# A change to a kernel

A Trainium2 kernel in raw Bass. Each change is traced through the code before it is run; then its result is given, and at the end why.

## The reference

~~~python
import numpy as np
import jax
import jax.numpy as jnp
def _softmax(x, axis=-1):
    return jax.nn.softmax(x, axis=axis)
def _gelu(x):
    return jax.nn.gelu(x, approximate=True)
def _silu(x):
    return jax.nn.silu(x)
def _sigmoid(x):
    return jax.nn.sigmoid(x)
def _layernorm(x, axis=-1, eps=1e-5):
    m = jnp.mean(x, axis=axis, keepdims=True)
    v = jnp.var(x, axis=axis, keepdims=True)
    return (x - m) / jnp.sqrt(v + eps)
def _scatter_add(tgt, idx, src, axis=0):
    return tgt.at[idx].add(src)
def _segment_sum(src, seg, n):
    return jax.ops.segment_sum(src, seg, n)
kernel_name = 'mk_conv_preact_d2_conv_nchw32_ba6612'
def setup_inputs(seed: int = 0):
    np.random.seed(seed)
    _w = jnp.asarray
    def _rec_inputs():
        import jax
        import jax.numpy as jnp
        _gk = jax.random.key(seed)
        x = -0.0001546 + 1 * jax.random.normal(jax.random.fold_in(_gk, 1), (8, 32, 512, 512), jnp.float32)
        return x
    x = _rec_inputs()
    def _L0_conv_setup():
        import jax, jax.numpy as jnp
        import numpy as np
        from jax import lax
        S_X = 0.05
        S_W = 0.01
        S_OUT = 0.1
        QMIN, QMAX = (-128.0, 127.0)
        N, C_IN, H, W = (16, 32, 512, 512)
        C_OUT, KH, KW = (32, 3, 3)
        def _quantize(v, scale):
            return jnp.clip(jnp.round(v / scale), QMIN, QMAX)
        key = jax.random.key(seed)
        kx, kw, kb = jax.random.split(key, 3)
        x = jax.random.normal(kx, (N, C_IN, H, W), dtype=jnp.float32)
        weight = jax.random.normal(kw, (C_OUT, C_IN, KH, KW), dtype=jnp.float32) * 0.02
        bias = jax.random.normal(kb, (C_OUT,), dtype=jnp.float32) * 0.1
        return {'x': x, 'weight': weight, 'bias': bias}
    _L0_conv_all = _L0_conv_setup()
    _L0_conv_in = {k: v for k, v in _L0_conv_all.items() if k in ('weight', 'bias', )}
    del _L0_conv_all
    def _L1_conv_setup():
        import jax, jax.numpy as jnp
        import numpy as np
        K = 5
        def _adaptive_pool_matrix(size: int, k: int) -> jnp.ndarray:
            P = np.zeros((k, size), np.float32)
            for i in range(k):
                s = i * size // k
                e = -(-(i + 1) * size // k)
                P[i, s:e] = 1.0 / (e - s)
            return jnp.asarray(P)
        key = jax.random.key(seed)
        k1, k2, k3 = jax.random.split(key, 3)
        B, Cin, Cout, H, W = (8, 32, 32, 256, 256)
        x = jax.random.normal(k1, (B, Cin, H, W), jnp.float32)
        conv_w = jax.random.normal(k2, (Cout, Cin), jnp.float32) * (1.0 / np.sqrt(Cin))
        conv_b = jax.random.normal(k3, (Cout,), jnp.float32) * 0.01
        return {'x': x, 'conv_w': conv_w, 'conv_b': conv_b}
    _L1_conv_all = _L1_conv_setup()
    _L1_conv_in = {k: v for k, v in _L1_conv_all.items() if k in ('conv_w', 'conv_b', )}
    del _L1_conv_all
    return {
        "x": x,
        "L0_conv_weight": _L0_conv_in["weight"],
        "L0_conv_bias": _L0_conv_in["bias"],
        "L1_conv_conv_w": _L1_conv_in["conv_w"],
        "L1_conv_conv_b": _L1_conv_in["conv_b"],
    }
def reference(x, L0_conv_weight, L0_conv_bias, L1_conv_conv_w, L1_conv_conv_b):
    import jax
    import jax.numpy as jnp
    def _L0_conv_ref(x, weight, bias):
        import jax, jax.numpy as jnp
        import numpy as np
        from jax import lax
        S_X = 0.05
        S_W = 0.01
        S_OUT = 0.1
        QMIN, QMAX = (-128.0, 127.0)
        N, C_IN, H, W = (16, 32, 512, 512)
        C_OUT, KH, KW = (32, 3, 3)
        def _quantize(v, scale):
            return jnp.clip(jnp.round(v / scale), QMIN, QMAX)
        x_q = _quantize(x, S_X)
        w_q = _quantize(weight, S_W)
        acc = lax.conv_general_dilated(x_q, w_q, window_strides=(1, 1), padding=((1, 1), (1, 1)), rhs_dilation=(1, 1), dimension_numbers=('NCHW', 'OIHW', 'NCHW'))
        out_fp = acc * (S_X * S_W) + bias[None, :, None, None]
        out_q = jnp.clip(jnp.round(out_fp / S_OUT), QMIN, QMAX)
        return out_q * S_OUT
    def _L1_conv_ref(x, conv_w, conv_b):
        import jax, jax.numpy as jnp
        import numpy as np
        K = 5
        def _adaptive_pool_matrix(size: int, k: int) -> jnp.ndarray:
            P = np.zeros((k, size), np.float32)
            for i in range(k):
                s = i * size // k
                e = -(-(i + 1) * size // k)
                P[i, s:e] = 1.0 / (e - s)
            return jnp.asarray(P)
        B, Cin, H, W = x.shape
        feat = jnp.einsum('bihw,oi->bohw', x, conv_w) + conv_b[None, :, None, None]
        C = feat.shape[1]
        Ph = _adaptive_pool_matrix(H, K)
        Pw = _adaptive_pool_matrix(W, K)
        filt = jnp.einsum('kh,bchw,lw->bckl', Ph, feat, Pw)
        pad = (K - 1) // 2
        if (K - 1) % 2 == 0:
            p = ((pad, pad), (pad, pad))
        else:
            p = ((pad + 1, pad), (pad + 1, pad))
        inp = feat.reshape(1, B * C, H, W)
        w = filt.reshape(B * C, 1, K, K)
        out = jax.lax.conv_general_dilated(inp, w, window_strides=(1, 1), padding=p, dimension_numbers=('NCHW', 'OIHW', 'NCHW'), feature_group_count=B * C)
        return out.reshape(B, C, H, W)
    def _gn(v, G=16, eps=1e-5):
        B_, C_, H_, W_ = v.shape
        g = v.reshape(B_, G, C_ // G, H_, W_)
        m = jnp.mean(g, axis=(2, 3, 4), keepdims=True)
        s = jnp.var(g, axis=(2, 3, 4), keepdims=True)
        return ((g - m) / jnp.sqrt(s + eps)).reshape(v.shape)
    def _ln_c(v, eps=1e-6):
        m = jnp.mean(v, axis=1, keepdims=True)
        s = jnp.var(v, axis=1, keepdims=True)
        return (v - m) / jnp.sqrt(s + eps)
    def _ln_t(v, eps=1e-5):
        m = jnp.mean(v, axis=-1, keepdims=True)
        s = jnp.var(v, axis=-1, keepdims=True)
        return (v - m) / jnp.sqrt(s + eps)
    def _to_tokens(v):
        B_, C_, H_, W_ = v.shape
        return v.reshape(B_, C_, H_ * W_).transpose(0, 2, 1)
    def _from_tokens(t, like):
        B_, C_, H_, W_ = like.shape
        return t.transpose(0, 2, 1).reshape(B_, C_, H_, W_)
    x = x + _L0_conv_ref(_gn(x), L0_conv_weight, L0_conv_bias)
    x = x + _L1_conv_ref(_gn(x), L1_conv_conv_w, L1_conv_conv_b)
    return x
_drawn_inputs = setup_inputs
def setup_inputs(seed=0):
    import zlib
    import numpy as np
    out = dict(_drawn_inputs(seed))
    spreads = {}
    factors = {}
    for name, (base, spread) in spreads.items():
        noise = np.random.default_rng([zlib.crc32(name.encode()), seed]).standard_normal(out[name].shape)
        drawn = base * np.exp(spread * noise) if base else spread * noise
        out[name] = jnp.asarray(drawn.astype(out[name].dtype))
    for name, factor in factors.items():
        out[name] = (out[name] * factor).astype(out[name].dtype)
    return out
~~~

## The kernel

This version passes the check below. Parts that the changes do not touch are left out, as marked.

~~~python
from contextlib import ExitStack
import concourse.bass as bass
from concourse import mybir
ALU = mybir.AluOpType
ACT = mybir.ActivationFunctionType
AX = mybir.AxisListType
F32 = mybir.dt.float32
F16 = mybir.dt.float16
BF16 = mybir.dt.bfloat16
I8 = mybir.dt.int8
P = 128
C = 32
H = W = 512
Q = P // C
GROUP = 2
NBINS = 5
S_X, S_W, S_OUT = 0.05, 0.01, 0.1
EPS = 1e-5
JB = 8
B_CHUNKS = H // 4 // JB
X_SLOTS = 8
# ... lines 22 to 25 left out
ROWS_IN, ROWS_OUT = 64, 60
BLOCKS = -(-H // ROWS_OUT)
HW2 = W // 2
FP = HW2 + 2
STEPS = 8
XR_SLOTS = 3
FS = 64.0
def edges(i):
    return i * H // NBINS, -(-(i + 1) * H // NBINS)
SHARED = [edges(i + 1)[0] for i in range(NBINS - 1)]
# ... lines 36 to 60 left out
def weights_and_masks(nc, ctx, k, w0, b0, w1, b1):
    def tmp(name, shape, dt):
        return ctx.enter_context(nc.sbuf_tensor(name, shape, dt))
# ... lines 64 to 69 left out
    chain = ctx.enter_context(nc.semaphore("weights_chain"))
    n_loads = 0
    with nc.Block() as block:
# ... lines 73 to 82 left out
        def _(pool):
# ... lines 84 to 86 left out
            for q in range(Q):
# ... lines 88 to 96 left out
                pool.affine_select(out=m, in_=m, compare_op=ALU.not_equal, fill=1.0, base=-C * q,
                                   pattern=[[0, Q], [-1, C]], channel_multiplier=1).then_inc(pool_chain, 1)
                n += 1
        @block.scalar
        def _(act):
            act.wait_ge(loaded, 16 * (4 * Q + 1))
            act.activation(w0q[:, :, :], w0f[:, :, :], ACT.Identity, scale=1.0 / S_W).then_inc(quantised, 1)
            act.activation(k.q_bias[:, :], k.b0col[:, :], ACT.Identity, scale=1.0 / S_OUT).then_inc(quantised, 1)
# ... lines 105 to 141 left out
class Counted:
    def __init__(self, nc, ctx):
        self.nc, self.ctx, self.made = nc, ctx, []
    def __call__(self, name):
        s = self.ctx.enter_context(self.nc.semaphore(name))
        self.made.append(s)
        return s
    def start(self, eng):
        for s in self.made:
            eng.sem_inc(s, 1)
def wait(eng, semaphore, n):
    eng.wait_ge(semaphore, n + 1)
class GroupStatistics:
    LINKS = 9
    def __init__(self, nc, ctx, k, sem, name, width, ps):
        def tmp(n):
            return ctx.enter_context(nc.sbuf_tensor(f"{name}_{n}", [P, width], F32))
        self.k, self.ps, self.width = k, ps, width
        self.own_mean, self.mean, self.spread, self.root, self.half, self.rstd = (
            tmp(n) for n in ("own_mean", "mean", "spread", "root", "half", "rstd"))
        self.chain, self.given, self.product_done, self.var_ready, self.root_done = (
            sem(f"{name}_{n}") for n in ("chain", "given", "product_done", "var_ready", "root_done"))
    def link(self, dve, t, n, ins):
        ins.then_inc(self.chain, 1)
        wait(dve, self.chain, t * self.LINKS + n)
    def vector_means(self, dve, t, own):
        dve.tensor_copy(self.own_mean[:, :], own[:, :, 0]).then_inc(self.given, 1)
    def vector_spread(self, dve, t, own):
        wait(dve, self.product_done, t * 2 + 1)
# ... lines 171 to 173 left out
        dve.tensor_tensor(self.spread[:, :], self.spread[:, :], own[:, :, 1], ALU.add).then_inc(self.given, 1)
    def vector_variance(self, dve, t):
        wait(dve, self.product_done, t * 2 + 2)
        dve.tensor_scalar(self.spread[:, :], self.ps[:, 1, 0:self.width], EPS, None, ALU.add).then_inc(self.var_ready, 1)
    def vector_rstd(self, dve, t):
        wait(dve, self.root_done, t + 1)
# ... lines 180 to 184 left out
    def tensor(self, pe, t):
        for i, rhs in enumerate((self.own_mean, self.spread)):
            wait(pe, self.given, t * 2 + i + 1)
            pe.matmul(self.ps[:, i, 0:self.width], self.k.same_group[:, :], rhs[:, :], start=True, stop=True).then_inc(self.product_done, 1)
    def scalar(self, act, t):
        wait(act, self.var_ready, t + 1)
        act.activation(self.root[:, :], self.spread[:, :], ACT.Sqrt).then_inc(self.root_done, 1)
def quantised_conv(nc, nb, k, x, x1, own, sums):
    with ExitStack() as ctx:
        def sb(name, shape, dt):
            return ctx.enter_context(nc.sbuf_tensor(name, shape, dt))
        sem = Counted(nc, ctx)
        N = B_CHUNKS
        xt = sb("b_x", [P, X_SLOTS, JB, W], F32)
# ... lines 199 to 212 left out
        ps = ctx.enter_context(nc.psum_tensor("b_ps", [P, 3, 2, 512], F32))
        ps_g = ctx.enter_context(nc.psum_tensor("b_ps_g", [P, 2, 512], F32))
        x_loaded = [sem(f"b_x_loaded{s}") for s in range(X_SLOTS)]
        x1_stored = [ctx.enter_context(nc.semaphore(f"b_x1_stored{s}")) for s in range(X_SLOTS)]
        starter = sb("b_starter", [P, X_SLOTS], F32)
        stream_loaded = [sem(f"b_stream_loaded{s}") for s in range(2)]
        stream_read = [sem(f"b_stream_read{s}") for s in range(2)]
        first_read = sem("b_first_read")
        rounded = sem("b_rounded")
        cast = sem("b_cast")
        conv_done = sem("b_conv_done")
        out_rounded = sem("b_out_rounded")
        added = sem("b_added")
        scales = sem("b_scales")
        padded = sem("b_padded")
        measured = sem("b_measured")
        chain = sem("b_chain")
        all_taken = sem("b_all_taken")
        aggregated = sem("b_aggregated")
        gs = GroupStatistics(nc, ctx, k, sem, "b_gs", 1, ps_g)
# ... lines 233 to 235 left out
        def wait_stored(eng, s, n):
            eng.wait_ge(x1_stored[s], n + 16)
        xv = x.rearrange("b c (n j r) w -> b n r c j w", j=JB, r=4)
        next_x = x[1:nb, :, :, :].rearrange("b c (n j r) w -> b n r c j w", j=JB, r=4)
        x1v = x1.rearrange("b c (n j r) w -> b n r c j w", j=JB, r=4)
        def loads_at(b, n):
            return (b + 1) * (2 * LOAD) + (0 if n < AHEAD else LOAD if n < AHEAD + X_SLOTS else 2 * LOAD)
        def load_chunk(sp, xv, b, n):
            s = n % X_SLOTS
            for r in range(Q):
                sp.dma_start(xt[C * r:C * r + C, s, :, :], xv[b, n, r, :, :, :]).then_inc(x_loaded[s], 16)
# ... lines 247 to 251 left out
        def _(sp):
            sem.start(sp)
            wait(sp, padded, 1)
            for i, n in enumerate([*range(AHEAD, N), *range(AHEAD)]):
                if i >= X_SLOTS:
                    wait(sp, first_read, i - X_SLOTS + 1)
                load_chunk(sp, xv, 0, n)
            def body(b, more):
                for n in range(N + 1):
                    m = n + X_SLOTS - 3
                    if AHEAD <= m < N:
                        wait_stored(sp, m % X_SLOTS, b * (2 * LOAD) + (LOAD if m >= X_SLOTS else 0))
                        load_chunk(sp, xv, b, m)
                    elif more and N <= m < N + AHEAD:
                        wait_stored(sp, m % X_SLOTS, b * (2 * LOAD) + 2 * LOAD)
                        load_chunk(sp, next_x, b, m - N)
                    if more and n < STREAMED:
                        for h in range(2):
                            wait(sp, stream_read[h], b * STREAMED + n)
# ... lines 271 to 273 left out
            wait(sp, first_read, N - AHEAD)
# ... lines 275 to 278 left out
        def _(act):
            wait(act, padded, 1)
            def round_x(b, n):
                if n == 0:
                    wait(act, scales, b + 1)
                wait(act, x_loaded[n % X_SLOTS], loads_at(b, n))
                wait(act, cast, b * N + n)
                act.activation(x8[:, :, :], xt[:, n % X_SLOTS, :, :], ACT.Identity, bias=shift[:, :],
                               scale=scale[:, :]).then_inc(rounded, 1)
            def widen_x(b, n):
                wait(act, rounded, b * N + n + 1)
                wait(act, conv_done, b * (G * N) + max(0, G * (n - XQ_SLOTS + 1) + 1))
                act.activation(xq[:, n % XQ_SLOTS, :, 1:W + 1], x8[:, :, :], ACT.Identity).then_inc(cast, 1)
            def round_out(b, n, i):
                g = G * n + i
                wait(act, conv_done, b * (G * N) + g + 1)
                if i % 2 == 0:
                    wait(act, added, b * (2 * N) + max(0, g // 2 - 1))
                act.activation(q8[:, i // 2, 2 * (i % 2):2 * (i % 2) + 2, :], ps[:, g % 3, :, :], ACT.Identity,
                               bias=k.q_bias[:, :], scale=S_X * S_W / S_OUT).then_inc(out_rounded, 1)
# ... lines 299 to 317 left out
        def _(pe):
            def body(b, more):
                for n in range(N):
                    for i in range(G):
                        g = G * n + i
                        wait(pe, out_rounded, b * (G * N) + max(0, g - 2))
                        if i == 0:
                            wait(pe, cast, b * N + n + 1)
                        if i == G - 1 and n < N - 1:
                            wait(pe, cast, b * N + n + 2)
                        for j in range(2):
# ... lines 329 to 341 left out
                            last = inner(2, False, True)
                        last.then_inc(conv_done, 1)
# ... lines 344 to 350 left out
        def _(dve):
            for s in range(XQ_SLOTS):
                dve.memset(xq[:, s, :, 0:1], 0.0)
                last = dve.memset(xq[:, s, :, W + 1:W + 2], 0.0)
            last.then_inc(padded, 1)
            TAIL = 2 + 2 * NSEG + 1
            def take(tile, n, j0, rows):
                for j in range(rows):
                    last = dve.bn_stats(st_x[:, n * JB + j0 + j, :], tile[:, j, :])
                return last
            def means(t):
                dve.bn_aggr(mv_x[:, 0, :], st_x[:, :, :]).then_inc(aggregated, 1)
                wait(dve, aggregated, t + 1)
                gs.vector_means(dve, t, mv_x)
            def new_scales(t):
                gs.vector_rstd(dve, t)
                gs.link(dve, t, 9, dve.tensor_scalar(scale[:, :], gs.rstd[:, :], 1.0 / S_X, None, ALU.mult))
                dve.scalar_tensor_tensor(shift[:, :], gs.mean[:, :], -1.0, scale[:, :], ALU.mult, ALU.mult).then_inc(scales, 1)
            def body(b, more):
                tail = [0]
                def link(ins):
                    tail[0] += 1
                    ins.then_inc(chain, 1)
                    wait(dve, chain, b * TAIL + tail[0])
                for n in range(N):
                    s = n % X_SLOTS
                    for m in TAKEN[n] if more else ():
                        if m < RESIDENT:
                            wait(dve, x_loaded[m], loads_at(b + 1, m))
                            last = take(xt[:, m, :, :], m, 0, JB)
                        else:
                            for h in range(2):
                                wait(dve, stream_loaded[h], b * (STREAMED * LOAD) + (m - RESIDENT + 1) * LOAD)
                                take(xs[:, h, :, :], m, JB // 2 * h, JB // 2).then_inc(stream_read[h], 1)
                    if more and n == N - 2:
                        last.then_inc(all_taken, 1)
                        wait(dve, all_taken, b + 1)
                        dve.memset(gate[:, :], 0.0)
                        means(b + 1)
                    for h in range(2):
                        g = 2 * n + h
                        wait(dve, out_rounded, b * (G * N) + 2 * g + 2)
                        rows = xt[:, s, 4 * h:4 * h + 4, :]
                        dve.scalar_tensor_tensor(rows, q8[:, h, :, :], S_OUT, rows, ALU.mult, ALU.add).then_inc(added, 1)
# ... lines 395 to 398 left out
                    wait(dve, added, b * (2 * N) + 2 * n + 2)
# ... lines 400 to 405 left out
                    for i in range(0, NBINS - 1, 2):
                        lo, step = SHARED[i], SHARED[i + 1] - SHARED[i]
                        last = dve.tensor_copy(cols[:, i:i + 2, n * JB:(n + 1) * JB],
                                               xt[:, s, :, lo:lo + step + 1:step].rearrange("p j i -> p i j"))
                    last.then_inc(measured, 1)
                    if more and n == N - 2:
                        gs.vector_variance(dve, b + 1)
                wait(dve, measured, b * N + N)
# ... lines 414 to 425 left out
            for i, n in enumerate([*range(AHEAD, N), *range(AHEAD)]):
                wait(dve, x_loaded[n % X_SLOTS], LOAD * (i // X_SLOTS + 1))
                last = take(xt[:, n % X_SLOTS, :, :], n, 0, JB).then_inc(first_read, 1)
            wait(dve, first_read, N)
# ... lines 430 to 437 left out
        def _(pool):
            def body(b):
                for n in range(N):
                    s = n % X_SLOTS
                    wait(pool, measured, b * N + n + 1)
                    for r in range(Q):
                        pool.dma_start(x1v[b, n, r, :, :, :], xt[C * r:C * r + C, s, :, :]).then_inc(x1_stored[s], 16)
# ... lines 445 to 450 left out
def statistics_of_x1(nc, nb, k, own, mean, rstd):
    with ExitStack() as ctx:
        sem = Counted(nc, ctx)
        ps = ctx.enter_context(nc.psum_tensor("s_ps", [P, 2, 512], F32))
        gs = GroupStatistics(nc, ctx, k, sem, "s_gs", nb, ps)
        kept = sem("s_kept")
        block = ctx.enter_context(nc.Block())
        @block.sync
        def _(sp):
            sem.start(sp)
# ... lines 461 to 467 left out
        def _(dve):
# ... lines 469 to 474 left out
            wait(dve, kept, 1)
def filters(nc, nb, k, sums, mean, rstd, table_d, bias_d):
    lots = -(-nb // 4)
    with ExitStack() as ctx:
        def sb(name, shape, dt=F32):
            return ctx.enter_context(nc.sbuf_tensor(name, shape, dt))
        def sem(name):
            return ctx.enter_context(nc.semaphore(name))
# ... lines 483 to 490 left out
        bsplit = sb("f_bsplit", [1, nb, 2, 16, C], F16)
        ps = ctx.enter_context(nc.psum_tensor("f_ps", [P, 3, 512], F32))
        chain, bins_ready, products, scaled, tables_ready, stored = (
            sem(n) for n in ("f_chain", "f_bins_ready", "f_products", "f_scaled", "f_tables_ready", "f_stored"))
        block = ctx.enter_context(nc.Block())
        @block.tensor
        def _(pe):
# ... lines 498 to 501 left out
            for b in range(nb):
                col, lot = C * (b % 4), b // 4
                pe.matmul(ps[col:col + C, 1, 32 * lot:32 * lot + 25], k.w1t[0:C, :], pooled[0:C, b, :], start=True, stop=True)
            for b in range(nb):
                last = pe.matmul(ps[0:1, 2, C * b:C * b + C], mr[0:C, b:b + 1], k.w1t[0:C, :], start=True, stop=True)
            last.then_inc(products, 1)
        @block.vector
        def _(dve):
# ... lines 510 to 515 left out
            for i in range(NBINS):
                link(dve.tensor_copy(rows[:, :, i, :], sums[:, :, 2 * i, :]))
                if i < NBINS - 1:
                    link(dve.scalar_tensor_tensor(rows[:, :, i, :], sums[:, :, 2 * i + 1, :], k.below[:, i:i + 1],
                                                  rows[:, :, i, :], ALU.mult, ALU.add))
                if i > 0:
                    link(dve.scalar_tensor_tensor(rows[:, :, i, :], sums[:, :, 2 * i - 1, :], k.above[:, i - 1:i],
                                                  rows[:, :, i, :], ALU.mult, ALU.add))
            link(dve.tensor_copy(bins[:, :, :, :], rows[:, :, :, 0:NBINS]))
            link(dve.tensor_tensor(bins[:, :, :, 0:NBINS - 1], bins[:, :, :, 0:NBINS - 1], rows[:, :, :, NBINS:], ALU.add))
            dve.tensor_tensor(bins[:, :, :, 1:NBINS], bins[:, :, :, 1:NBINS], rows[:, :, :, NBINS:], ALU.add).then_inc(bins_ready, 1)
            dve.wait_ge(products, 1)
            for b in range(nb):
                link(dve.tensor_tensor(pooled[:, b, :], ps[:, 0, 25 * b:25 * b + 25],
                                       k.bin_weight[:, :, :].rearrange("p i l -> p (i l)"), ALU.mult))
                link(dve.tensor_scalar(pooled[:, b, :], pooled[:, b, :], mean[:, b:b + 1], rstd[:, b:b + 1],
                                       ALU.subtract, ALU.mult))
            dve.tensor_tensor(mr[:, :], mean[:, :], rstd[:, :], ALU.mult).then_inc(scaled, 1)
            dve.wait_ge(products, 2)
            for lot in range(lots):
                n = min(4, nb - 4 * lot) * C
                link(dve.tensor_scalar(fl[0:n, lot, :], ps[0:n, 1, 32 * lot:32 * lot + 25], FS, k.b1col[0:n, :], ALU.mult, ALU.add))
                link(dve.tensor_copy(split[0:n, lot, 0, :], fl[0:n, lot, :]))
                link(dve.tensor_tensor(split[0:n, lot, 1, :], fl[0:n, lot, :], split[0:n, lot, 0, :], ALU.subtract))
                v = split[0:n, lot, :, :].rearrange("p t (k l) -> p t k l", k=NBINS)
                for u in range(NBINS):
                    for p_in in range(2):
                        for p_out in range(2):
                            ds = [d for d in range(3) if 0 <= 2 * (d - 1) + p_in - p_out + 2 < NBINS]
                            l0 = 2 * (ds[0] - 1) + p_in - p_out + 2
                            last = dve.tensor_copy(table[0:n, lot, p_in, :, ds[0]:ds[-1] + 1, p_out, ROWS_IN - NBINS + 1 + u],
                                                   v[:, :, NBINS - 1 - u, l0:l0 + 2 * len(ds) - 1:2])
                link(last)
            for b in range(nb):
                link(dve.tensor_tensor(brow[0:1, b, :], k.b1row[0:1, :], ps[0:1, 2, C * b:C * b + C], ALU.subtract))
            link(dve.tensor_copy(bsplit[0:1, :, 0, 0, :], brow[0:1, :, :]))
            link(dve.tensor_tensor(bsplit[0:1, :, 1, 0, :], brow[0:1, :, :], bsplit[0:1, :, 0, 0, :], ALU.subtract))
            n = 1
            while n < 16:
                for t in range(2):
                    link(dve.tensor_copy(bsplit[0:1, :, t, n:2 * n, :], bsplit[0:1, :, t, 0:n, :]))
                n *= 2
            dve.nop().then_inc(tables_ready, 1)
        @block.sync
        def _(sp):
            sp.wait_ge(tables_ready, 1)
            for lot in range(lots):
                n = min(4, nb - 4 * lot)
                for a in range(2):
                    sp.dma_start(table_d[4 * lot:4 * lot + n, a, :, :, :].rearrange("b o t m -> b o (t m)"),
                                 table[0:n * C, lot, a, :, :, :, :].rearrange("p t d e m -> p (t d e m)")).then_inc(stored, 16)
            sp.dma_start(bias_d.rearrange("(a b) t n -> a (b t n)", a=1),
                         bsplit[0:1, :, :, :, :].rearrange("p b t r o -> p (b t r o)")).then_inc(stored, 16)
            sp.wait_ge(stored, 16 * (2 * lots + 1))
def depthwise(nc, nb, k, x1, rstd, table_d, bias_d, out):
# ... lines 571 to 592 stand in the diff
        N = BLOCKS
        TILES = N * STEPS
        assert TILES % XR_SLOTS == 0
        last_rows = H - ROWS_OUT * (N - 1)
        def valid(i):
            return (2 if i == 0 else 0), min(ROWS_IN, H + 2 - ROWS_OUT * i)
# ... lines 599 to 775 stand in the diff
    table_d = nc.dram_tensor("table_scratch", [nb, 2, C, 2, P * 6], F16).ap()
    bias_d = nc.dram_tensor("bias_scratch", [nb, 2, 512], F16).ap()
    with ExitStack() as ctx:
        def sb(name, shape, dt):
            return ctx.enter_context(nc.sbuf_tensor(name, shape, dt))
        k = Consts()
        k.same_group = sb("same_group", [P, P], F32)
        k.same_channel = sb("same_channel", [P, P], F32)
        k.w0main = sb("w0main", [P, 3, Q, C], BF16)
        k.w0edge = sb("w0edge", [P, 3, C], BF16)
        k.w1t = sb("w1t", [P, C], F32)
        k.wf = sb("w1_diag", [P, Q, C], F32)
        k.wh = sb("w1_high", [P, Q, C], F16)
        k.wl = sb("w1_low", [P, Q, C], F16)
        k.b0col = sb("b0col", [P, 1], F32)
        k.q_bias = sb("q_bias", [P, 1], F32)
        k.b1col = sb("b1col", [P, 1], F32)
        k.b1row = sb("b1row", [1, C], F32)
        k.below = sb("below", [P, NBINS - 1], F32)
        k.above = sb("above", [P, NBINS - 1], F32)
        k.bin_weight = sb("bin_weight", [P, NBINS, NBINS], F32)
        k.inside = sb("inside", [P, 3, 2, ROWS_IN], F16)
        own = sb("own", [P, nb, 2], F32)
        mean = sb("mean", [P, nb], F32)
        rstd = sb("rstd", [P, nb], F32)
        with ExitStack() as tmp:
            weights_and_masks(nc, tmp, k, w0, b0, w1, b1)
        with nc.sbuf_tensor("sums", [P, nb, NSEG, 2 * NBINS - 1], F32) as sums:
            quantised_conv(nc, nb, k, x, x1, own, sums)
            statistics_of_x1(nc, nb, k, own, mean, rstd)
            filters(nc, nb, k, sums, mean, rstd, table_d, bias_d)
        depthwise(nc, nb, k, x1, rstd, table_d, bias_d, out)
_INS = ["x", "L0_conv_weight", "L0_conv_bias", "L1_conv_conv_w", "L1_conv_conv_b"]
_OUTS = [((8, 32, 512, 512), "float32")]
def kernel(**inputs):
    import numpy as _np
    import concourse.bacc as _bacc
    from concourse import mybir as _mybir
    from concourse.bass_utils import run_bass_kernel_spmd as _run
    nc = _bacc.Bacc("TRN2", target_bir_lowering=False, num_devices=1)
    arrays, args = {}, []
    for name in _INS:
        a = _np.ascontiguousarray(inputs[name])
        arrays[f"in_{name}_dram"] = a
        args.append(nc.dram_tensor(f"in_{name}_dram", a.shape, _mybir.dt.from_np(a.dtype), kind="ExternalInput").ap())
    for i, (shape, dtype) in enumerate(_OUTS):
        dt = _mybir.dt.from_np(_np.dtype(dtype))
        args.append(nc.dram_tensor(f"out_{i}_dram", shape, dt, kind="ExternalOutput").ap())
    conv_preact_2(nc, *args)
    r = _run(nc, [arrays], core_ids=[0])
    got = tuple(r.results[0][f"out_{i}_dram"] for i in range(len(_OUTS)))
    return got[0]
~~~

## The check

Each version is built for the chip and then run in the instruction-level simulator with its race detector on. The run must end, and the outputs must be finite and agree with the reference within bounds. A version can fail by a data race, a semaphore race, a deadlock, NaN or inf, wrong values, a read of memory that it has not written, or a refusal by the build. The simulator fills memory that was never written with NaN and refuses most reads of bytes that still belong to an earlier tile. The race detector takes semaphore waits and drains, with what follows from them, as order. Queue order serves between TensorE's matmuls and transposes, except in the row-tile case below; on another engine it does not order a compute instruction's write after an earlier compute instruction's read, whatever the distance. It also counts as data races, when nothing orders them, two engines on one PSUM bank and 32-partition quadrant, reads included; two matmuls from different row tiles of one tiling mode into one bank and quadrant; and two Pool instructions in which different Q7 cores both read or both write the same 16 partitions, the cores being counted from each operand's start partition. A wait on an engine's compute instruction covers its earlier compute instructions. Most reads of SBUF or PSUM bytes last written under another tensor's name are refused, padding included.

## Change 1, to the kernel above

~~~diff
--- before.py
+++ after.py
@@ -571,22 +571,24 @@
     with ExitStack() as ctx:
         def sb(name, shape, dt):
             return ctx.enter_context(nc.sbuf_tensor(name, shape, dt))
-        def sem(name):
-            return ctx.enter_context(nc.semaphore(name))
+        sem = Counted(nc, ctx)
         xt = sb("c_x", [P, ROWS_IN, P], F32)
         z = sb("c_z", [P, 2, 2, 2, ROWS_IN, ROWS_IN // 2], F16)
         feat = sb("c_feat", [P, 2, 2, C, FP], F16)
         tt = sb("c_tt", [P, C, 2, 3, 2 * ROWS_IN], F16)
         xr = sb("c_xr", [P, XR_SLOTS, 4, W], F32)
-        bias = sb("c_bias", [P, 512], F16)
+        bias = sb("c_bias", [P, 2, 512], F16)
         rs = sb("c_rs", [P, 1], F32)
         cps = ctx.enter_context(nc.psum_tensor("c_cps", [P, 2, 8, P], F32))
         tps = ctx.enter_context(nc.psum_tensor("c_tps", [P, 2, 4, HW2], F32))
         x1_loaded, bias_loaded = sem("c_x1_loaded"), sem("c_bias_loaded")
         t_loaded = [sem(f"c_t_loaded{i}") for i in range(4)]
         xr_loaded = [sem(f"c_xr_loaded{i}") for i in range(XR_SLOTS)]
-        stored = [sem(f"c_stored{i}") for i in range(XR_SLOTS)]
-        zero_rows, cleared, rs_ready = sem("c_zero_rows"), sem("c_cleared"), sem("c_rs_ready")
+        stored = [ctx.enter_context(nc.semaphore(f"c_stored{i}")) for i in range(XR_SLOTS)]
+        starter = sb("c_starter", [P, XR_SLOTS], F32)
+        def wait_stored(eng, s, n):
+            eng.wait_ge(stored[s], n + 16)
+        zero_rows, cleared = sem("c_zero_rows"), sem("c_cleared")
         zh_done, zl_done = sem("c_zh_done"), sem("c_zl_done")
         conv_done, fh_done, fl_done = sem("c_conv_done"), sem("c_fh_done"), sem("c_fl_done")
         band_done, summed = sem("c_band_done"), sem("c_summed")
@@ -599,177 +601,210 @@
         def rows_out(i):
             return min(ROWS_OUT, H - ROWS_OUT * i)
         x1v = x1.rearrange("b c h (q w) -> b q c h w", q=Q)
+        assert nb % 2 == 0
+        PAIRS = nb // 2
+        def count(p, e, each, n):
+            return p * (2 * each) + (e * each + n)
+        def own(j):
+            return (0, j) if j < N else (1, 0)
+        def another(p, e):
+            return not (isinstance(p, int) and p == PAIRS - 1 and e == 1)
+        def run(eng, group):
+            group(0, 0, 0, True, False)
+            if PAIRS > 1:
+                with eng.Fori(0, PAIRS - 1) as p:
+                    for e in range(2):
+                        for j in range(1, N + 1):
+                            group(p, e, j, True, True)
+            for e in range(2):
+                for j in range(1, N + 1):
+                    group(PAIRS - 1, e, j, e == 0 or j < N, True)
         block = ctx.enter_context(nc.Block())
         @block.sync
         def _(sp):
-            def load_x1(b, i):
-                sp.wait_ge(zh_done, b * (4 * N) + 4 * i)
-                sp.wait_ge(zl_done, b * (4 * N) + 4 * i)
+            def load_x1(p, e, j):
+                if (e, j) != (0, 0):
+                    wait(sp, zl_done, count(p, e, 4 * N, 4 * j))
+                de, i = own(j)
                 lo, hi = valid(i)
                 r0 = ROWS_OUT * i - 2
                 for q in range(Q):
-                    sp.dma_start(xt[C * q:C * q + C, lo:hi, :], x1v[b, q, :, r0 + lo:r0 + hi, :]).then_inc(x1_loaded, 16)
-            def load_xr(b, i, s):
+                    sp.dma_start(xt[C * q:C * q + C, lo:hi, :], x1v[e + de::2][p, q, :, r0 + lo:r0 + hi, :]).then_inc(x1_loaded, 16)
+            def load_xr(p, e, i, s):
                 m = STEPS * i + s
-                sp.wait_ge(stored[m % XR_SLOTS], b * (TILES // XR_SLOTS * 16) + (m // XR_SLOTS) * 16)
+                wait_stored(sp, m % XR_SLOTS, count(p, e, TILES // XR_SLOTS * 16, m // XR_SLOTS * 16))
                 n, r0 = rows_out(i), ROWS_OUT * i
                 sp.dma_start(xr[0:n, m % XR_SLOTS, :, :],
-                             x1[b, 4 * s:4 * s + 4, r0:r0 + n, :].rearrange("c h w -> h c w")).then_inc(xr_loaded[m % XR_SLOTS], 16)
-            sp.wait_ge(cleared, 1)
-            with sp.Fori(0, nb) as b:
-                load_x1(b, 0)
-                sp.wait_ge(conv_done, b * TILES)
-                sp.dma_start(bias[0:2, :], bias_d[b, :, :]).then_inc(bias_loaded, 16)
-                sp.wait_ge(band_done, b * TILES)
-                for g in range(4):
-                    for p_in in range(2):
-                        src = table_d[b, p_in, 8 * g:8 * g + 8, :, :].rearrange("o t (f m) -> (o t f) m", m=P)[:, 1:ROWS_IN + 1]
-                        src = bass.AP(tensor=src.tensor, offset=src.offset, ap=[[1, ROWS_IN]] + [list(v) for v in src.ap][-2:])
-                        dst = tt[ROWS_IN * p_in:ROWS_IN * p_in + ROWS_IN, 8 * g:8 * g + 8, :, :, :]
-                        sp.dma_start(dst.rearrange("k o t d (e h) -> k (o t d e) h", e=2), src).then_inc(t_loaded[g], 16)
-                for i in range(N + 1):
-                    for s in range(STEPS):
-                        if i >= 1:
-                            load_xr(b, i - 1, s)
-                        if i + 1 < N and s == 2:
-                            load_x1(b, i + 1)
+                             x1[e::2][p, 4 * s:4 * s + 4, r0:r0 + n, :].rearrange("c h w -> h c w")).then_inc(xr_loaded[m % XR_SLOTS], 16)
+            def load_bias(p, e):
+                sp.dma_start(bias[0:2, e % 2, :], bias_d[e::2][p, :, :]).then_inc(bias_loaded, 16)
+            def load_table(p, e, g):
+                for p_in in range(2):
+                    src = table_d[e::2][p, p_in, 8 * g:8 * g + 8, :, :].rearrange("o t (f m) -> (o t f) m", m=P)[:, 1:ROWS_IN + 1]
+                    src = bass.AP(tensor=src.tensor, offset=src.offset, ap=[[1, ROWS_IN]] + [list(v) for v in src.ap][-2:])
+                    dst = tt[ROWS_IN * p_in:ROWS_IN * p_in + ROWS_IN, 8 * g:8 * g + 8, :, :, :]
+                    sp.dma_start(dst.rearrange("k o t d (e h) -> k (o t d e) h", e=2), src).then_inc(t_loaded[g], 16)
+            def group(p, e, j, pointwise, banded):
+                if not banded:
+                    load_x1(p, e, 0)
+                    load_bias(p, 0)
+                    for g in range(4):
+                        load_table(p, e, g)
+                for s in range(STEPS):
+                    if banded:
+                        load_xr(p, e, j - 1, s)
+                    if pointwise and j == N and s in (5, 7):
+                        wait(sp, band_done, count(p, e, TILES, TILES - STEPS + s - 3))
+                        load_table(p, e + 1, (s - 5) // 2)
+                    if pointwise and j == N and s == 7:
+                        for g in (2, 3):
+                            wait(sp, band_done, count(p, e, TILES, TILES - STEPS + 2 * g + 2))
+                            load_table(p, e + 1, g)
+                    if s == 2 and pointwise and (j < N - 1 or another(p, e)):
+                        load_x1(p, e, j + 1)
+                    if s == 2 and pointwise and j == N - 1 and another(p, e):
+                        load_bias(p, e + 1)
+            sem.start(sp)
+            wait(sp, cleared, 1)
+            run(sp, group)
         @block.gpsimd
         def _(pool):
-            pool.memset(bias[:, :], 0.0)
+            for m in range(XR_SLOTS):
+                pool.dma_start(starter[0:1, m:m + 1], x1[0, 0, 0:1, 0:1]).then_inc(stored[m], 16)
+            pool.memset(bias[:, :, :], 0.0)
             pool.memset(feat[:, :, :, :, 0:1].rearrange("p a b c d -> p (a b c) d"), 0.0)
             pool.memset(feat[:, :, :, :, FP - 1:FP].rearrange("p a b c d -> p (a b c) d"), 0.0).then_inc(cleared, 1)
-            def store(b, i, s):
-                m = STEPS * i + s
-                n, r0 = rows_out(i), ROWS_OUT * i
-                pool.wait_ge(summed, b * TILES + m + 1)
-                pool.dma_start(out[b, 4 * s:4 * s + 4, r0:r0 + n, :].rearrange("c h w -> h c w"),
-                               xr[0:n, m % XR_SLOTS, :, :]).then_inc(stored[m % XR_SLOTS], 16)
-            with pool.Fori(0, nb) as b:
-                for i in range(N):
-                    for s in range(STEPS):
-                        store(b, i, s)
+            wait(pool, cleared, 1)
+            def group(p, e, j, pointwise, banded):
+                if not banded:
+                    return
+                for s in range(STEPS):
+                    m = STEPS * (j - 1) + s
+                    n, r0 = rows_out(j - 1), ROWS_OUT * (j - 1)
+                    wait(pool, summed, count(p, e, TILES, m + 1))
+                    pool.dma_start(out[e::2][p, 4 * s:4 * s + 4, r0:r0 + n, :].rearrange("c h w -> h c w"),
+                                   xr[0:n, m % XR_SLOTS, :, :]).then_inc(stored[m % XR_SLOTS], 16)
+            run(pool, group)
             for m in range(XR_SLOTS):
-                pool.wait_ge(stored[m], nb * (TILES // XR_SLOTS) * 16)
+                wait_stored(pool, m, nb * (TILES // XR_SLOTS) * 16)
         def taken(part):
             return slice(64 * (part // 2) + part % 2, 64 * (part // 2) + 64, 2)
-        def ready(eng, b, i):
-            eng.wait_ge(x1_loaded, b * (N * Q * 16) + (i + 1) * (Q * 16))
-            if i in (0, N - 1):
-                eng.wait_ge(zero_rows, b * 2 + (1 if i == 0 else 2))
-        def convert_order(i, s):
-            out = []
-            if 1 <= i < N and s < 2:
-                out.append((i, 2 + s))
-            if i + 1 < N and s >= STEPS - 2:
-                out.append((i + 1, s - (STEPS - 2)))
-            return out
+        def convert_order(p, e, j, s):
+            if 1 <= j and s < 2:
+                return [(j, 2 + s)]
+            if s >= STEPS - 2 and (j + 1 < N or another(p, e)):
+                return [(j + 1, s - (STEPS - 2))]
+            return []
         @block.scalar
         def _(act):
-            def high(b, i, part):
-                ready(act, b, i)
-                if i == 0:
-                    act.wait_ge(conv_done, b * TILES)
-                else:
-                    act.wait_ge(conv_done, b * TILES + STEPS * (i - 1) + 4 * (part // 2 + 1))
+            def high(p, e, j, part):
+                wait(act, x1_loaded, count(p, e, N * Q * 16, (j + 1) * (Q * 16)))
+                if j in (0, N - 1, N) and part % 2 == 0:
+                    wait(act, zero_rows, count(p, e, 2, 2 if j == N - 1 else 3 if j == N else 1))
+                if (e, j) != (0, 0):
+                    wait(act, conv_done, count(p, e, TILES, STEPS * (j - 1) + 4 * (part // 2 + 1)))
                 act.activation(z[:, 0, part // 2, part % 2, :, :], xt[:, ::-1, taken(part)], ACT.Identity,
                                scale=rs[:, :]).then_inc(zh_done, 1)
-            act.wait_ge(cleared, 1)
-            with act.Fori(0, nb) as b:
-                act.wait_ge(rs_ready, b + 1)
-                for part in range(4):
-                    high(b, 0, part)
-                for i in range(N):
-                    act.wait_ge(band_done, b * TILES + max(0, STEPS * (i - 1)))
-                    for s in range(STEPS):
-                        for blk, part in convert_order(i, s):
-                            high(b, blk, part)
-                        act.wait_ge(conv_done, b * TILES + STEPS * i + s + 1)
-                        dst = feat[:, i % 2, 0, :, 1:FP - 1].rearrange("p o (q j) -> p o q j", q=Q)[:, :, :, 8 * s:8 * s + 8]
-                        act.activation(dst, cps[:, s % 2, :, :].rearrange("p j (q o) -> p o q j", q=Q), ACT.Identity).then_inc(fh_done, 1)
+            def group(p, e, j, pointwise, banded):
+                if not pointwise:
+                    return
+                if not banded:
+                    for part in range(4):
+                        high(p, e, 0, part)
+                else:
+                    wait(act, band_done, count(p, e, TILES, STEPS * (j - 1)))
+                for s in range(STEPS):
+                    for blk, part in convert_order(p, e, j, s):
+                        high(p, e, blk, part)
+                    wait(act, conv_done, count(p, e, TILES, STEPS * j + s + 1))
+                    dst = feat[:, (e * N + j) % 2, 0, :, 1:FP - 1].rearrange("p o (q j) -> p o q j", q=Q)[:, :, :, 8 * s:8 * s + 8]
+                    act.activation(dst, cps[:, s % 2, :, :].rearrange("p j (q o) -> p o q j", q=Q), ACT.Identity).then_inc(fh_done, 1)
+            wait(act, cleared, 1)
+            run(act, group)
         @block.vector
         def _(dve):
-            def low(b, i, part):
-                dve.wait_ge(zh_done, b * (4 * N) + 4 * i + part + 1)
+            def low(p, e, j, part):
+                wait(dve, zh_done, count(p, e, 4 * N, 4 * j + part + 1))
                 dve.scalar_tensor_tensor(z[:, 1, part // 2, part % 2, :, :], xt[:, ::-1, taken(part)], rs[:, :],
                                          z[:, 0, part // 2, part % 2, :, :], ALU.mult, ALU.subtract).then_inc(zl_done, 1)
-            dve.wait_ge(cleared, 1)
-            with dve.Fori(0, nb) as b:
-                dve.wait_ge(zh_done, b * (4 * N))
-                dve.wait_ge(zl_done, b * (4 * N))
-                dve.tensor_copy(rs[:, :], rstd[:, bass.ds(b, 1)]).then_inc(rs_ready, 1)
-                dve.memset(xt[:, 0:2, :], 0.0).then_inc(zero_rows, 1)
-                dve.wait_ge(rs_ready, b + 1)
-                dve.wait_ge(zero_rows, b * 2 + 1)
-                for part in range(4):
-                    low(b, 0, part)
-                for i in range(N + 1):
-                    for s in range(STEPS):
-                        if i == N - 2 and s == 3:
-                            dve.wait_ge(zl_done, b * (4 * N) + 4 * (N - 1))
-                            dve.memset(xt[:, valid(N - 1)[1]:, :], 0.0).then_inc(zero_rows, 1)
-                        for blk, part in convert_order(i, s):
-                            if blk == N - 1 and part == 0:
-                                dve.wait_ge(zero_rows, b * 2 + 2)
-                            low(b, blk, part)
-                        if i < N:
-                            dve.wait_ge(fh_done, b * TILES + STEPS * i + s + 1)
-                            hi, lo = (feat[:, i % 2, t, :, 1:FP - 1].rearrange("p o (q j) -> p o q j", q=Q)[:, :, :, 8 * s:8 * s + 8]
-                                      for t in range(2))
-                            dve.tensor_tensor(lo, cps[:, s % 2, :, :].rearrange("p j (q o) -> p o q j", q=Q), hi,
-                                              ALU.subtract).then_inc(fl_done, 1)
-                        if i >= 1:
-                            m = STEPS * (i - 1) + s
-                            n = rows_out(i - 1)
-                            dve.wait_ge(band_done, b * TILES + m + 1)
-                            dve.wait_ge(xr_loaded[m % XR_SLOTS], b * (TILES // XR_SLOTS * 16) + (m // XR_SLOTS + 1) * 16)
-                            for p in range(2):
-                                res = xr[0:n, m % XR_SLOTS, :, :].rearrange("h c (j p) -> h p c j", p=2)[:, p, :, :]
-                                last = dve.scalar_tensor_tensor(res, tps[ROWS_IN * p:ROWS_IN * p + n, s % 2, :, :], 1.0 / FS,
-                                                                res, ALU.mult, ALU.add)
-                            last.then_inc(summed, 1)
+            def group(p, e, j, pointwise, banded):
+                if not banded:
+                    dve.tensor_copy(rs[:, :], rstd[:, 0:1])
+                    dve.memset(xt[:, 0:2, :], 0.0).then_inc(zero_rows, 1)
+                    for part in range(4):
+                        low(p, e, 0, part)
+                for s in range(STEPS):
+                    if pointwise and s == 3 and j == N - 2:
+                        wait(dve, zl_done, count(p, e, 4 * N, 4 * (N - 1)))
+                        dve.memset(xt[:, valid(N - 1)[1]:, :], 0.0).then_inc(zero_rows, 1)
+                    if pointwise and s == 3 and j == N - 1 and another(p, e):
+                        wait(dve, zl_done, count(p, e, 4 * N, 4 * N))
+                        dve.memset(xt[:, 0:2, :], 0.0)
+                        dve.tensor_copy(rs[:, :], rstd[:, e + 1::2][:, bass.ds(p, 1)]).then_inc(zero_rows, 1)
+                    for blk, part in convert_order(p, e, j, s) if pointwise else ():
+                        low(p, e, blk, part)
+                    if pointwise:
+                        wait(dve, fh_done, count(p, e, TILES, STEPS * j + s + 1))
+                        hi, lo = (feat[:, (e * N + j) % 2, t, :, 1:FP - 1].rearrange("p o (q j) -> p o q j", q=Q)[:, :, :, 8 * s:8 * s + 8]
+                                  for t in range(2))
+                        dve.tensor_tensor(lo, cps[:, s % 2, :, :].rearrange("p j (q o) -> p o q j", q=Q), hi,
+                                          ALU.subtract).then_inc(fl_done, 1)
+                    if banded:
+                        m = STEPS * (j - 1) + s
+                        n = rows_out(j - 1)
+                        wait(dve, band_done, count(p, e, TILES, m + 1))
+                        wait(dve, xr_loaded[m % XR_SLOTS], count(p, e, TILES // XR_SLOTS * 16, (m // XR_SLOTS + 1) * 16))
+                        for h in range(2):
+                            res = xr[0:n, m % XR_SLOTS, :, :].rearrange("h c (j p) -> h p c j", p=2)[:, h, :, :]
+                            last = dve.scalar_tensor_tensor(res, tps[ROWS_IN * h:ROWS_IN * h + n, s % 2, :, :], 1.0 / FS,
+                                                            res, ALU.mult, ALU.add)
+                        last.then_inc(summed, 1)
+            wait(dve, cleared, 1)
+            run(dve, group)
         @block.tensor
         def _(pe):
             wh = k.wh[:, :, :].rearrange("p q o -> p (q o)")
             wl = k.wl[:, :, :].rearrange("p q o -> p (q o)")
-            def pointwise(b, i, s):
+            def pointwise(p, e, j, s):
                 if s % 4 == 0:
-                    pe.wait_ge(zl_done, b * (4 * N) + 4 * i + 2 * (s // 4 + 1))
+                    wait(pe, zl_done, count(p, e, 4 * N, 4 * j + 2 * (s // 4 + 1)))
+                de, i = own(j)
                 if i == 0 and s == 0:
-                    pe.wait_ge(bias_loaded, b * 16 + 16)
-                pe.wait_ge(fl_done, b * TILES + max(0, STEPS * i + s - 1))
+                    wait(pe, bias_loaded, count(p, e, 16, de * 16 + 16))
+                wait(pe, fl_done, count(p, e, TILES, max(0, STEPS * j + s - 1)))
                 m = 1 if i == 0 else 2 if i == N - 1 else 0
                 inside = k.inside[:, m, :, :].rearrange("p a h -> p (a h)")
                 flat = cps[:, s % 2, :, :].rearrange("p j n -> p (j n)")
                 for h in range(2):
-                    pe.matmul(flat[:, 512 * h:512 * h + 512], inside, bias[:, :], start=True, stop=False)
-                    for j in range(4 * h, 4 * h + 4):
-                        zh, zl = (z[:, t, s // 4, :, :, 8 * (s % 4) + j].rearrange("p a h -> p (a h)") for t in range(2))
-                        dst = cps[:, s % 2, j, :]
+                    pe.matmul(flat[:, 512 * h:512 * h + 512], inside, bias[:, (e + de) % 2, :], start=True, stop=False)
+                    for c in range(4 * h, 4 * h + 4):
+                        zh, zl = (z[:, t, s // 4, :, :, 8 * (s % 4) + c].rearrange("p a h -> p (a h)") for t in range(2))
+                        dst = cps[:, s % 2, c, :]
                         pe.matmul(dst, zh, wh, start=False, stop=False)
                         pe.matmul(dst, zh, wl, start=False, stop=False)
-                        last = pe.matmul(dst, zl, wh, start=False, stop=(j % 4 == 3))
+                        last = pe.matmul(dst, zl, wh, start=False, stop=(c % 4 == 3))
                 last.then_inc(conv_done, 1)
-            def banded(b, i, s):
+            def banded(p, e, i, s):
                 if s == 0:
-                    pe.wait_ge(fl_done, b * TILES + STEPS * (i + 1))
+                    wait(pe, fl_done, count(p, e, TILES, STEPS * (i + 1)))
                 if i == 0 and s % 2 == 0:
-                    pe.wait_ge(t_loaded[s // 2], b * 32 + 32)
-                pe.wait_ge(summed, b * TILES + max(0, STEPS * i + s - 1))
+                    wait(pe, t_loaded[s // 2], count(p, e, 32, 32))
+                wait(pe, summed, count(p, e, TILES, max(0, STEPS * i + s - 1)))
                 for o in range(4 * s, 4 * s + 4):
                     n = 0
                     for d in range(3):
                         for tp, fp in ((0, 0), (0, 1), (1, 0)):
-                            last = pe.matmul(tps[:, s % 2, o % 4, :], tt[:, o, tp, d, :], feat[:, i % 2, fp, o, d:d + HW2],
+                            last = pe.matmul(tps[:, s % 2, o % 4, :], tt[:, o, tp, d, :], feat[:, (e * N + i) % 2, fp, o, d:d + HW2],
                                              start=(n == 0), stop=(n == 8))
                             n += 1
                 last.then_inc(band_done, 1)
-            with pe.Fori(0, nb) as b:
-                for i in range(N + 1):
-                    for s in range(STEPS):
-                        if i < N:
-                            pointwise(b, i, s)
-                        if i >= 1:
-                            banded(b, i - 1, s)
+            def group(p, e, j, do_pointwise, do_banded):
+                for s in range(STEPS):
+                    if do_pointwise:
+                        pointwise(p, e, j, s)
+                    if do_banded:
+                        banded(p, e, j - 1, s)
+            run(pe, group)
 def conv_preact_2(nc, x, w0, b0, w1, b1, out):
     nb = x.shape[0]
     x1 = nc.dram_tensor("x1_scratch", [nb, C, H, W], F32).ap()
~~~

### Trace

Step 1. Inventory of the diff, in order.
- `sem = Counted(nc, ctx)`: every semaphore of `depthwise` except `stored` begins with one increment from `sem.start(sp)`, and `wait` adds 1.
- `bias` becomes [P, 2, 512], with one slot per image parity.
- `stored` becomes plain semaphores plus `starter` [P, 3] and `wait_stored` (+16). `rs_ready` goes.
- `count`, `own`, `another` and `run` replace `Fori(0, nb)` with a loop over pairs. Group j=N carries the next image's block 0 beside the old image's block 8.
- sync: `load_x1`, `load_xr`, `load_bias`, `load_table` and their schedule.
- gpsimd: starter DMAs, memsets, stores.
- scalar, vector, tensor: indices, `zero_rows`, `rs`, and feat slots `(e * N + j) % 2`.

Step 2. Constants: H=512, so N=9, TILES=72 and 24 tiles per xr slot per image. nb=8 gives PAIRS=4. `run` issues group(0,0,0), then the Fori over p=0..2, then p=3 unrolled. The only group without pointwise work is (3,1,9).

Step 3. Space. Bytes per partition: xt 32768, z 32768, feat 66048, tt 49152, xr 24576, bias 2048, rs 4, starter 12, in all 207376. The constants come to 512+512+768+192+128+512+256+256+12+128+16+16+100+768+64+32+32 = 4304. The total is 211680 against the about 208 KiB usable, so about 1.1 KiB remains. Rounding the few small tensors up to 32 bytes costs about 200 bytes.

Step 4. Can a wait pass on the starting increment alone? `wait(sp, cleared, 1)` needs 2: start and the last pool memset, in either order. `wait(pe, fl_done, 0)` needs 1; the first DVE increment of `fl_done` comes after the matmuls behind that wait, so only the start can meet it. For `stored`, `wait_stored(..., 0)` needs 16 from the starter DMA. The first real store to a slot follows `summed`, which follows `xr_loaded`, which follows that wait, so the two DMAs never share the semaphore in flight. The final threshold is 16+8*24*16, and that matches.

Step 5. Are rs and the zero rows safe without `rs_ready`? At j=8, s=3, DVE waits `zl_done` 36, so block 8's four conversions (and their `zh_done`) are over. It then writes rows 0:2 and rs and raises `zero_rows` to the next image's 1. ACT waits for count 3 of the old image (2 per image, plus 1) at parts 0 and 2 of j=9. DVE's own `low` reaches these writes through `zh_done`. Sync writes only rows 2:64 for block 0, so rows 0:2 are not touched. For block 8, `valid(8)` ends at 34; the memset of rows 34:64 waits `zl_done` 32, and the DMA writes rows 0:34. These are disjoint.

Step 6. Bias and tables. The bias slot for image e+1 is filled at j=8, s=2, after `load_xr` waited for tile 55 of image e to be stored; PE had by then left image e-1's pointwise matmuls. PE takes `bias_loaded` 32 at j=9. Tables: at s=5 the wait is 64+2=66, so o 0..7 are finished and g=0 may be replaced; at s=7 it is 68 for g=1, then 70 and 72. The tail wait on 72 follows the last `load_xr`, so no cycle forms.

Step 7. feat parity across images: e=0, j=9 gives slot 1, and e=1, block 0 gives (9+0)%2=1. e=1, j=9 gives 18%2=0, which is the slot of e=0, block 0. ACT's `band_done` wait of 8*(j-1) frees block j-2. z halves are released by `conv_done` 8*(j-1)+4 or +8. The cps slot waits for `fl_done` two tiles back. Each carries over the image boundary in count.

Step 8. Does block j+1 always hold the data its index means? Run sync by hand, e=0:
- group 0: `load_x1(p, e, 0)`, then at s=2 `load_x1(…, 1)`.
- group 1 at s=2: block 2. Group 7: block 8.
- group 8: `another` is true, so `load_x1(…, 9)`. `own(9)` = (1, 0), the next image's block 0. Correct.
- group 9: pointwise is true and `another` is true, so `load_x1(…, 10)`. This must be the next image's block 1, because its group 1 loads index 2.

`own` reads `return (0, j) if j < N else (1, 0)`. So `own(10)` = (1, 0), and the load takes i=0 again: `valid(0)` = (2, 64) and r0=-2, that is, image rows 0..61 into xt rows 2..63. Block 1 has r0=58 and needs rows 58..121 in xt 0..63.

Step 9. Is the wrong block replaced or skipped before use? `convert_order(p, e, 9, 6)` gives (10, 0), and s=7 gives (10, 1). `high` with j=10 waits `x1_loaded` 11*64, exactly the count that load reaches. The next group (e+1, j=1) converts (1, 2) and (1, 3) from the same xt and then waits for `load_x1(…, 2)`. No other load of block 1 exists for images 1 to 7; only image 0 gets it, from group 0. PE's `pointwise(p, e+1, 1, s)` then multiplies z made from block 0's rows, with rows 0:2 zero. Every index in `pointwise` is at most 9, so `own` is right there and only the load is off.

Step 10. Consequence. feat for block 1 of seven images holds features of rows -2..61, and banded block 1 adds their depthwise result to the true x1 rows 60..119 from xr. All bytes are written, so nothing is NaN or unwritten; the load at index 10 waits `zl_done` 40, so no race arises. The second branch is a 5x5 sum with pooled filters of about 0.01 to 0.02 per tap on unit-variance features, so roughly 0.05 to 0.1 against values near 1. The code keeps high and low f16 parts to hold far smaller errors than that. The bound itself is not printed, which leaves a little room.

Step 11. Weighing. Semaphore counts, slots, starters and space close on the lines above. The certain fault is `own(10)`, met on every schedule for images 1 to 7: block 0 loaded twice, block 1 never. The run should end without a race, and the comparison with the reference should fail on rows 60..119.

Verdict before the run: it gives wrong values (chance of passing: 4 in 100).

### Result

The version gave wrong values.

~~~text
output 0 (8, 32, 512, 512): relative error 1.287e-01 (under 2e-2 is asked for); farthest at (7, 13, 88, 421): 2.673959255218506 for -1.7740702629089355
~~~

## Trying a fix

Step 8 found it: `own(10)` reloads block 0 instead of block 1. The farthest element, (7, 13, 88, 421), fits: image 7, row 88 of step 10's rows 60..119. A repair can give `own` the next image's block index, `j - N`; `load_x1` then follows.

~~~diff
--- before.py
+++ after.py
@@ -607,5 +607,5 @@
             return p * (2 * each) + (e * each + n)
         def own(j):
-            return (0, j) if j < N else (1, 0)
+            return (0, j) if j < N else (1, j - N)
         def another(p, e):
             return not (isinstance(p, int) and p == PAIRS - 1 and e == 1)
~~~

Index 9 still gives (1, 0), so PE's use of `own` is unchanged. Index 10 gives (1, 1): four loads as before, now image rows 58..121 into xt rows 0:64. These also overwrite the zero rows, but only after `zl_done` 40 of the old image's count, when block 0 is converted. Counts and space stay the same. The remaining risk is a second wrong value hidden under this one, which the recounted slots and counts make unlikely. Chance of passing: 95 in 100.

The patched version passed the check.

The run confirms the cure: with `(1, j - N)` the outputs agree with the reference, and no race or stall hidden behind the wrong values appeared; the patched version was not run on a chip. The patch adds no wait and gives up none of the overlap between images. Mending `own` is enough, because `load_x1` takes `valid(i)`, `r0` and the source rows from it.

## Why change 1 failed

The rule is index arithmetic in the code itself: an index j counted on from one image must map to the next image's block j - N, for every index that a caller passes. Before the change `load_x1(b, i)` got a block's own number, at most N - 1, and the next turn of `Fori(0, nb)` began again at 0. A chip would be harmed too, since the DMA is given the wrong source address (not run).

The trace in hindsight. Step 8 decided it, and steps 9 and 11 put the damage in the right place; they hold.

Step 10 is false in "roughly 0.05 to 0.1 against values near 1" as a measure of the damage: the worst element printed is off by about 4.45. That size was a guess. If the printed relative error is a norm over the whole output, 7/8 of 60/512 of the rows is about 10 % of it, so the local relative error is near 0.4; with the guessed size the total would have been about 0.016 to 0.032, astride the 2e-2 limit. The result settles step 10's doubt about the bound, and the pass of the patched version shows that no second fault lay behind this one in the check.

To carry over. When a pipelined loop is carried across images, evaluate the index mapping at every index the prefetch reaches, past the first one beyond the boundary: here 10, where the calls of `own` in `pointwise` stop at 9.
